# A change to a kernel

A Trainium2 kernel in raw Bass. Each change is traced through the code before it is run; then its result is given, and at the end why.

## The inputs

The reference program's inputs, by name, type and shape:

~~~text
L0_attn_x: float32 [8, 1024, 128]
L0_attn_A_log: float32 [128, 16]
L0_attn_D_param: float32 [128]
L0_attn_Wd: float32 [128, 128]
L0_attn_bd: float32 [128]
L0_attn_WB: float32 [128, 16]
L0_attn_bB: float32 [16]
L0_attn_WC: float32 [128, 16]
L0_attn_bC: float32 [16]
L0_attn_Wr: float32 [128, 4]
L0_attn_br: float32 [4]
L0_attn_up_w: float32 [4, 128, 512]
L0_attn_up_b: float32 [4, 512]
L0_attn_down_w: float32 [4, 512, 128]
L0_attn_down_b: float32 [4, 128]
L0_attn_ln_w: float32 [128]
L0_attn_ln_b: float32 [128]
L0_ffn_w_gate: int32 [384, 128]
L0_ffn_w_up: int32 [384, 128]
L0_ffn_w_down: int32 [128, 384]
~~~

## The kernel

This version passes the check below. Parts that the changes do not touch are left out, as marked.

~~~python
from contextlib import ExitStack
import numpy as np
import concourse.bass as bass
from concourse import mybir
F32 = mybir.dt.float32
F32R = mybir.dt.float32r
BF16 = mybir.dt.bfloat16
I32 = mybir.dt.int32
ALU = mybir.AluOpType
ACT = mybir.ActivationFunctionType
X = mybir.AxisListType.X
NB, L, D = 8, 1024, 128
S = 16
E, F = 4, 512
NF = F // 128
H = 384
NH = H // 128
HALF = 512
NJ = HALF // 128
EPS = 1e-5
INV127 = 1.0 / 127.0
CLIP_B, CLIP_H = 2.0, 100.0
SAFE_B, SAFE_H = 1.98, 90.0
NDECAY = 8
NPROD = 4
FIRST_FULL, LAST_FULL = 3, 6
Y_GROUPS = [(0, 3), (3, 6), (6, 8)]
DE = D + E
PE_STEPS = [
    (0, "B", "y_turn"), (1, "C", "x_turn", 0), (2, "B", "up", 0), (3, "B", "up", 1), (4, "C", "ff_up", 0),
    (5, "B", "down", 0), (7, "C", "ff_down", 0), (8, "B", "up", 2), (9, "B", "down", 1), (10, "P", "z"),
    (11, "P", "bc"), (12, "B", "up", 3), (13, "B", "down", 2), (14, "C", "x_turn", 1), (15, "B", "up", 4),
    (16, "B", "down", 3), (17, "C", "ff_up", 1), (18, "B", "up", 5), (19, "P", "b_turn"), (20, "B", "down", 4),
    (22, "B", "up", 6), (23, "C", "ff_down", 1), (25, "B", "down", 5), (26, "P", "b_spread", 0),
    (27, "P", "b_spread", 1), (27, "B", "up", 7), (28, "B", "down", 6), (30, "B", "down", 7), (31, "P", "flag"),
]
ACT_STEPS = [
    (0, "B", "y_copy"), (1, "B", "router_exp"), (2, "C", "x_high", 0), (2, "B", "silu", 0), (3, "B", "silu", 1),
    (4, "C", "gate", 0), (6, "A", "decay", 1), (8, "B", "silu", 2), (10, "P", "z_copy"), (11, "P", "bc_copy"),
    (12, "B", "silu", 3), (13, "A", "decay", 2), (13, "P", "softplus"), (13, "P", "bc_mid"), (14, "C", "x_high", 1),
    (15, "B", "silu", 4), (17, "C", "gate", 1), (18, "B", "silu", 5), (19, "A", "decay", 3), (22, "B", "silu", 6),
    (23, "P", "x_scaled"), (27, "B", "silu", 7), (28, "P", "decay_bound"), (28, "P", "decay", 0),
]
DVE_STEPS = [
    (1, "B", "router_shift"), (2, "C", "x_low", 0), (2, "C", "stats", 1, 0), (3, "B", "router_pick"),
    (4, "C", "norm", 1, 0), (5, "C", "ff_mul", 0), (7, "B", "weigh", 0), (8, "C", "ff_sum", 0),
    (9, "C", "stats", 1, 1), (10, "C", "norm", 0, 2), (11, "B", "weigh", 1), (12, "C", "norm", 1, 1),
    (14, "B", "weigh", 2), (15, "C", "x_low", 1), (16, "P", "bc_low"), (17, "B", "weigh", 3), (18, "C", "ff_mul", 1),
    (19, "B", "stats", 0, 0), (20, "P", "b_max"), (20, "P", "delta"), (21, "B", "weigh", 4), (22, "B", "norm", 0, 0),
    (24, "C", "ff_sum", 1), (26, "B", "stats", 0, 1), (26, "B", "weigh", 5), (27, "C", "norm", 1, 2),
    (27, "P", "bound", 0), (28, "P", "bound", 1), (28, "B", "norm", 0, 1), (29, "B", "weigh", 6),
    (30, "P", "majorant"), (31, "P", "flag"), (31, "B", "weigh", 7),
]
POOL_STEPS = [
    (3, "C", "rstd", 1, 0), (5, "C", "affine", 1), (8, "B", "mix", 0), (9, "C", "rstd", 0, 2), (10, "C", "rstd", 1, 1),
    (12, "B", "mix", 1), (12, "P", "bc_rest"), (15, "B", "mix", 2), (18, "B", "mix", 3), (20, "B", "rstd", 0, 0),
    (22, "B", "mix", 4), (23, "B", "affine", 0), (25, "C", "rstd", 1, 2), (27, "B", "rstd", 0, 1),
    (27, "B", "mix", 5), (28, "P", "bound_input"), (30, "B", "mix", 6), (31, "B", "mix", 7),
]
FILLS = {
    "z": ["U0", "U1"], "bc": ["U0", "U1"], "up": ["U0", "U1", "U0", "U1"], "ff_up": ["U0", "U1"] * NH,
    "down": ["D"], "ff_down": ["D"], "y_turn": ["T"] * len(Y_GROUPS), "x_turn": ["T"],
    "b_turn": ["T"], "b_spread": ["T"], "flag": ["T"],
}
class Iteration:
    def __init__(self, i):
        full = not isinstance(i, int)
        offset = {"P": 1, "A": 0, "B": -1, "C": -2}
        self.b, self.runs, self.ran = {}, {}, {}
        for stage, d in offset.items():
            self.b[stage] = i + d
            self.runs[stage] = full or 0 <= i + d < NB
            self.ran[stage] = i + d if full else min(max(i + d, 0), NB)
    def tasks(self, steps, step):
        return [t[1:] for t in steps if t[0] == step and self.runs[t[1]]]
    def fills(self, bank, stage, task, k=0):
        before, count = 0, None
        per = {"P": 0, "B": 0, "C": 0}
        for t in PE_STEPS:
            n = sum(x == bank for x in FILLS[t[2]])
            per[t[1]] += n
            if t[1:] == (stage, *task):
                count = before + k + 1
            if self.runs[t[1]]:
                before += n
        assert count is not None
        return sum(per[s] * self.ran[s] for s in per) + count
def ssm_moe_ffn_kernel(nc, xT, x, a_log, d_param, wd, bd, wbc, bbc, wr, br, up_w, up_b, down_w, down_b,
                       ln_w, ln_b, wg, wu, wdn, ident_c, sel_c, rev_c, out):
    ctx = ExitStack()
    with ctx:
        def sb(name, shape, dt=F32):
            return ctx.enter_context(nc.sbuf_tensor(name, shape, dt))
        def pb(name, shape, dt=F32):
            return ctx.enter_context(nc.psum_tensor(name, shape, dt))
        def sem(name):
            return ctx.enter_context(nc.semaphore(name))
# ... lines 98 to 101 left out
        wg_sb = sb("wg_sb", [D, H], F32R)
        wu_sb = sb("wu_sb", [D, H], F32R)
# ... lines 104 to 116 left out
        identb = sb("identb", [128, 128], BF16)
        selcol = sb("selcol", [128, 2 * S])
        sel = sb("sel", [128, 2 * S, 128], BF16)
# ... lines 120 to 140 left out
        delta = sb("delta", [D, L])
        dx = sb("dx", [D, L])
        x_again = sb("x_again", [D, L])
        decay = sb("decay", [D, NDECAY, L])
# ... lines 145 to 157 left out
        weighed = sb("weighed", [128, 2, NJ, D])
# ... lines 159 to 161 left out
        x1h = sb("x1h", [D, HALF], F32R)
        x1l = sb("x1l", [D, HALF], F32R)
        hh = sb("hh", [128, NH, HALF])
# ... lines 165 to 168 left out
        rstd = sb("rstd", [128, 2, NJ])
        psB = pb("psB", [D, L])
        psC = pb("psC", [D, L])
        bank = {n: pb("ps" + n, [128, HALF]) for n in ("U0", "U1", "D", "T")}
        filled = {n: sem(f"filled_{n}") for n in bank}
        drained = {n: sem(f"drained_{n}") for n in bank}
        consts_in = sem("consts_in")
# ... lines 176 to 190 left out
        x_scaled = sem("x_scaled")
# ... lines 192 to 195 left out
        dx_ready = sem("dx_ready")
# ... lines 197 to 200 left out
        state_ready = sem("state_ready")
# ... lines 202 to 206 left out
        router_exp = sem("router_exp")
# ... lines 208 to 212 left out
        x_high = [sem(f"x_high{c}") for c in range(2)]
        def wait(eng, s, value):
            if not isinstance(value, int) or value > 0:
                eng.wait_ge(s, value)
        def wait_apart(eng, s, value):
            eng.wait_ge(consts_in, 16)
            wait(eng, s, value)
        def iterate(eng, body):
            for i in range(-1, FIRST_FULL):
                body(Iteration(i))
            with eng.Fori(FIRST_FULL, LAST_FULL + 1) as i:
                body(Iteration(i))
            for i in range(LAST_FULL + 1, NB + 2):
                body(Iteration(i))
        def half(t, c):
            return t[:, c * HALF:(c + 1) * HALF]
        def by_token(n):
            return bank[n][:, :].rearrange("p (j d) -> p j d", j=NJ)
# ... lines 231 to 253 left out
            def body(it):
                if it.runs["P"]:
                    b = it.b["P"]
                    wait(sp_, x_scaled, 2 * b)
                    wait(sp_, dx_ready, b)
                    sp_.dma_start(xT_sb[:, :], xT[b]).then_inc(xT_in, 16)
                if it.runs["A"]:
                    b = it.b["A"]
                    wait(sp_, prod_ready, S * b)
                    wait(sp_, x_again_in, 16 * b)
                    sp_.dma_start(x_again[:, :], xT[b]).then_inc(x_again_in, 16)
                if it.runs["B"]:
                    b = it.b["B"]
                    for c in range(2):
                        wait(sp_, affine_steps[c], 3 * b)
                        sp_.dma_start(xt[:, c, :, :], x[b].rearrange("(c j p) d -> c p j d", p=128, c=2)[c]
                                      ).then_inc(xt_in[c], 16)
                if it.runs["C"]:
                    b = it.b["C"]
                    for c in range(2):
                        wait(sp_, normed[c], 3 * b + 3)
                        sp_.dma_start(out[b].rearrange("(c j p) d -> c p j d", p=128, c=2)[c], x2[:, c, :, :]
                                      ).then_inc(out_done[c], 16)
# ... lines 277 to 281 left out
        def _(pe):
            def scan_operand(it, s, which):
                b = it.b["A"]
                ps, ready, used = (psB, b_ready, inp_ready) if which == 0 else (psC, c_ready, prod_ready)
                wait(pe, used, S * b + s)
                if which == 0 and s == 0:
                    wait(pe, bc_parts_ready, b + 1)
                for c in range(2):
                    mm = pe.matmul(half(ps, c), sel[:, which * S + s, :], half(bc_parts, c), start=True, stop=True)
                mm.then_inc(ready, 1)
            def fill(it, name, stage, task, k=0):
                wait(pe, drained[name], it.fills(name, stage, task, k) - 1)
            def run(it, stage, name, *args):
                b = it.b[stage]
                task = (name, *args)
                banks = FILLS[name]
                if name in ("z", "bc"):
                    wait(pe, xT_in, 16 * (b + 1))
                    for c in range(2):
                        fill(it, banks[c], stage, task)
                        pe.matmul(bank[banks[c]][:, :], (wd_sb if name == "z" else wbc_sb)[:, :], half(xT_sb, c),
                                  start=True, stop=True).then_inc(filled[banks[c]], 1)
                if name == "b_turn":
                    wait_apart(pe, drained["U1"], it.fills("U1", "P", ("bc",)))
                    fill(it, "T", stage, task)
                    for j in range(2 * NJ):
                        mm = pe.transpose(bank["T"][:, j * 32:j * 32 + 32], bcf[0:32, j * 128:(j + 1) * 128],
                                          ident[0:32, 0:32])
                    mm.then_inc(filled["T"], 1)
                if name == "b_spread":
                    (c,) = args
# ... lines 313 to 319 left out
                if name == "flag":
                    wait(pe, flag_steps, 3 * b + 3)
                    fill(it, "T", stage, task)
                    pe.matmul(bank["T"][0:1, 0:3], ones_col[:, :], over[:, :], start=True, stop=True
                              ).then_inc(filled["T"], 1)
                if name == "y_turn":
                    wait(pe, added, S * (b + 1))
                    for n, (j0, j1) in enumerate(Y_GROUPS):
                        fill(it, "T", stage, task, n)
                        for j in range(j0, j1):
                            mm = pe.matmul(bank["T"][:, (j - j0) * DE:(j - j0 + 1) * DE],
                                           y[:, j * 128:(j + 1) * 128], ident_wr[:, :], start=True, stop=True)
                        mm.then_inc(filled["T"], 1)
                if name == "up":
                    c, e = divmod(args[0], E)
                    for f in range(NF):
                        fill(it, banks[f], stage, task, f // 2)
                        pe.matmul(bank[banks[f]][:, :], up_sb[:, e, f * 128:(f + 1) * 128], half(y, c),
                                  start=True, stop=True).then_inc(filled[banks[f]], 1)
                if name == "down":
                    k = args[0]
                    e = k % E
                    fill(it, "D", stage, task)
                    pe.matmul(bank["D"][:, :], sel[:, 0, :],
                              bias_down[:, e, :, :].rearrange("p j d -> p (j d)"), start=True, stop=False,
                              skip_group_check=True)
                    for u in ("U0", "U1"):
                        wait(pe, drained[u], it.fills(u, "B", ("up", k), 1))
                    for j in range(NJ):
                        for f in range(NF):
                            mm = pe.matmul(bank["D"][:, j * 128:(j + 1) * 128],
                                           hid[:, k % 2, f, j * 128:(j + 1) * 128], down_sb[:, e * NF + f, :],
                                           start=False, stop=(f == NF - 1), skip_group_check=True)
                    mm.then_inc(filled["D"], 1)
                if name == "x_turn":
                    (c,) = args
                    wait(pe, normed[c], 3 * b + 2)
                    fill(it, "T", stage, task)
                    for j in range(NJ):
                        mm = pe.transpose(bank["T"][:, j * 128:(j + 1) * 128], x1[:, c, j, :], ident)
                    mm.then_inc(filled["T"], 1)
                if name == "ff_up":
                    (c,) = args
                    wait(pe, drained["T"], it.fills("T", stage, ("x_turn", c)))
                    for m in range(NH):
                        for u, w in (("U0", wg_sb), ("U1", wu_sb)):
                            fill(it, u, stage, task, m)
                            pe.matmul(bank[u][:, :], w[:, m * 128:(m + 1) * 128], x1h[:, :], start=True, stop=False)
                            pe.matmul(bank[u][:, :], w[:, m * 128:(m + 1) * 128], x1l[:, :], start=False, stop=True
                                      ).then_inc(filled[u], 1)
                if name == "ff_down":
                    (c,) = args
                    wait(pe, drained["U1"], it.fills("U1", stage, ("ff_up", c), NH - 1))
                    fill(it, "D", stage, task)
                    for j in range(NJ):
# ... lines 375 to 379 left out
            def body(it):
                for s in range(S):
                    if it.runs["A"]:
                        if s == 0:
                            scan_operand(it, 0, 0)
                        scan_operand(it, s, 1)
                    for t in it.tasks(PE_STEPS, 2 * s):
                        run(it, *t)
                    if it.runs["A"] and s + 1 < S:
                        scan_operand(it, s + 1, 0)
                    for t in it.tasks(PE_STEPS, 2 * s + 1):
                        run(it, *t)
# ... lines 392 to 395 left out
        def _(act):
# ... lines 397 to 401 left out
            def run(it, stage, name, *args):
# ... lines 403 to 438 left out
                if name == "decay_bound":
                    act.wait_ge(delta_next, b + 1)
                    nc.scalar.activation(amx[:, :], next_delta[:, :], ACT.Exp, scale=a_max[:, 0:1]
                                         ).then_inc(amx_ready, 1)
                if name == "decay":
                    for s in range(4 * args[0], 4 * args[0] + 4):
                        if s == 0:
                            act.wait_ge(delta_next, b + 1)
                        wait(act, state_ready, S * b + s - NDECAY + 1)
                        nc.scalar.activation(decay[:, s % NDECAY, :], next_delta[:, :], ACT.Exp, scale=a_sb[:, s:s + 1]
                                             ).then_inc(decay_ready, 1)
                if name == "y_copy":
                    wait(act, mixed, 8 * b)
                    for n, (j0, j1) in enumerate(Y_GROUPS):
                        act.wait_ge(filled["T"], it.fills("T", "B", ("y_turn",), n))
                        nc.scalar.activation(ytok[:, j0:j1, :].rearrange("p j d -> p (j d)"),
                                             bank["T"][:, 0:(j1 - j0) * DE], ACT.Copy).then_inc(drained["T"], 1)
                if name == "router_exp":
                    act.wait_ge(router_steps, 9 * b + 3)
                    nc.scalar.activation(ex[:, :, :], rs[:, :, :], ACT.Exp).then_inc(router_exp, 1)
                if name == "silu":
                    k = args[0]
                    for f in range(NF):
                        u = FILLS["up"][f]
                        act.wait_ge(filled[u], it.fills(u, "B", ("up", k), f // 2))
                        nc.scalar.activation(hid[:, k % 2, f, :], bank[u][:, :], ACT.Silu,
                                             bias=upb_sb[:, (k % E) * NF + f:(k % E) * NF + f + 1]
                                             ).then_inc(drained[u], 1)
                if name == "x_high":
                    (c,) = args
                    act.wait_ge(filled["T"], it.fills("T", stage, ("x_turn", c)))
                    nc.scalar.activation(x1h[:, :], bank["T"][:, :], ACT.Copy).then_inc(x_high[c], 1)
                if name == "gate":
                    (c,) = args
                    for m in range(NH):
                        act.wait_ge(filled["U0"], it.fills("U0", stage, ("ff_up", c), m))
                        nc.scalar.activation(hh[:, m, :], bank["U0"][:, :], ACT.Silu, scale=INV127
                                             ).then_inc(drained["U0"], 1)
            def body(it):
                for step in range(2 * S):
                    for t in it.tasks(ACT_STEPS, step):
                        run(it, *t)
            iterate(act, body)
        @block.vector
        def _(dve):
            v = nc.vector
            steps = [0]
            def setup(ins):
                steps[0] += 1
                ins.then_inc(setup_dve, 1)
                dve.wait_ge(setup_dve, steps[0])
# ... lines 490 to 515 left out
            def wide(t, n, d):
                return t.rearrange("p (n o) -> p n o", o=1).to_broadcast([128, n, d])
            def fast_input(s):
                v.tensor_tensor(inp[:, :], dx[:, :], psB[:, :], ALU.mult).then_inc(inp_ready, 1)
            def slow_input(b, s):
                dve.wait_ge(x_again_in, 16 * (b + 1))
                v.tensor_tensor(inp[:, :], delta[:, :], psB[:, :], ALU.mult).then_inc(slow_steps, 1)
                dve.wait_ge(slow_steps, 1)
                v.tensor_scalar(inp[:, :], inp[:, :], CLIP_B, -CLIP_B, ALU.min, ALU.max).then_inc(slow_steps, 1)
                dve.wait_ge(slow_steps, 2)
                dve.sem_clear(slow_steps)
                v.tensor_tensor(inp[:, :], inp[:, :], x_again[:, :], ALU.mult).then_inc(inp_ready, 1)
            def slow_scan(s):
                a = decay[:, s % NDECAY, :]
                def step(now, before):
                    if before is None:
                        v.tensor_copy(state[:, now], inp[:, now]).then_inc(slow_steps, 1)
                    else:
                        v.scalar_tensor_tensor(out=state[:, now], in0=a[:, now], scalar=state[:, before],
                                               in1=inp[:, now], op0=ALU.mult, op1=ALU.add).then_inc(slow_steps, 1)
                    dve.wait_ge(slow_steps, 1)
                    v.tensor_scalar(state[:, now], state[:, now], CLIP_H, -CLIP_H, ALU.min, ALU.max
                                    ).then_inc(slow_steps, 1)
                    dve.wait_ge(slow_steps, 2)
                    dve.sem_clear(slow_steps)
                step(slice(0, 1), None)
                with dve.Fori(1, L) as t:
                    step(bass.ds(t, 1), bass.ds(t - 1, 1))
                v.tensor_copy(state[:, L - 1:L], state[:, L - 1:L]).then_inc(state_ready, 1)
            def run(it, stage, name, *args):
# ... lines 546 to 548 left out
                    v.tensor_reduce(bmax[:, :], bank["T"][:, 0:64 * NJ].rearrange("p (j s) -> p j s", s=32)[:, :, 0:S],
                                    X, ALU.max, apply_absolute_value=True).then_inc(drained["T"], 1)
# ... lines 551 to 559 left out
                if name == "bound":
# ... lines 561 to 564 left out
                    v.tensor_tensor_reduce(half(bnd, c), half(next_delta, c), bank["T"][:, :], 1.0, 0.0,
                                           ALU.mult, ALU.max, peak[:, c:c + 1]).then_inc(drained["T"], 1)
                if name == "majorant":
                    dve.wait_ge(amx_ready, b + 1)
                    dve.wait_ge(bnd_ready, 2 * (b + 1))
                    wait(dve, state_ready, S * b)
                    v.tensor_tensor_scan(inp[:, :], amx[:, :], bnd[:, :], 0.0, ALU.mult, ALU.add
                                         ).then_inc(flag_steps, 1)
                    dve.wait_ge(flag_steps, 3 * b + 1)
# ... lines 574 to 577 left out
                if name == "flag":
                    dve.wait_ge(filled["T"], it.fills("T", "P", ("flag",)))
                    v.tensor_reduce(clip_flag[:, :], bank["T"][0:1, 0:3], X, ALU.max).then_inc(drained["T"], 1)
                    dve.wait_ge(drained["T"], it.fills("T", "P", ("flag",)))
                if name == "router_shift":
                    dve.wait_ge(drained["T"], it.fills("T", "B", ("y_turn",), len(Y_GROUPS) - 1))
                    v.tensor_tensor(rs[:, :, :], ytok[:, :, D:DE],
                                    br_sb[:, :].rearrange("p (o e) -> p o e", o=1).to_broadcast([128, 2 * NJ, E]),
                                    ALU.add).then_inc(router_steps, 1)
# ... lines 587 to 607 left out
                if name == "weigh":
                    k = args[0]
                    c, e = divmod(k, E)
                    dve.wait_ge(filled["D"], it.fills("D", "B", ("down", k)))
                    dve.wait_ge(router_steps, 9 * (b + 1))
                    wait(dve, mixed, 8 * b + k - 1)
                    v.tensor_tensor(weighed[:, k % 2, :, :], by_token("D"),
                                    top_w[:, c * NJ:(c + 1) * NJ, e:e + 1].to_broadcast([128, NJ, D]), ALU.mult
                                    ).then_inc(drained["D"], 1)
                if name in ("stats", "ff_sum"):
                    c = args[0]
                    n = 2 if name == "ff_sum" else args[1]
# ... lines 620 to 628 left out
                        v.scalar_tensor_tensor(out=x2[:, c, :, :].rearrange("p j d -> p (j d)"), in0=bank["D"][:, :],
                                               scalar=INV127, in1=x1[:, c, :, :].rearrange("p j d -> p (j d)"),
                                               op0=ALU.mult, op1=ALU.add).then_inc(drained["D"], 1)
# ... lines 632 to 651 left out
                if name == "x_low":
                    (c,) = args
                    dve.wait_ge(x_high[c], b + 1)
                    v.tensor_tensor(x1l[:, :], bank["T"][:, :], x1h[:, :].bitcast(F32), ALU.subtract
                                    ).then_inc(drained["T"], 1)
                if name == "ff_mul":
                    (c,) = args
                    for m in range(NH):
                        dve.wait_ge(drained["U0"], it.fills("U0", stage, ("ff_up", c), m))
                        dve.wait_ge(filled["U1"], it.fills("U1", stage, ("ff_up", c), m))
                        v.scalar_tensor_tensor(out=hh[:, m, :], in0=bank["U1"][:, :], scalar=INV127, in1=hh[:, m, :],
                                               op0=ALU.mult, op1=ALU.mult).then_inc(drained["U1"], 1)
            def body(it):
                b = it.b["A"]
                if it.runs["A"]:
                    dve.wait_ge(parts_ready, b + 1)
                    v.tensor_copy(bc_parts[:, :], parts[:, :]).then_inc(bc_parts_ready, 1)
                    v.tensor_tensor(dx[:, :], next_delta[:, :], xT_sb[:, :], ALU.mult).then_inc(dx_ready, 1)
                    clips = dve.value_load(clip_flag[0:1, 0:1], min_val=0, max_val=128)
                    with dve.If(clips > 0):
                        v.tensor_copy(delta[:, :], next_delta[:, :]).then_inc(slow_steps, 1)
                        dve.wait_ge(slow_steps, 1)
                        dve.sem_clear(slow_steps)
                    with dve.Else():
                        dve.nop()
                    dve.nop()
                for s in range(S):
                    if it.runs["A"]:
                        if s == 0:
                            wait_apart(dve, dx_ready, b + 1)
                        with dve.If(clips > 0):
                            dve.wait_ge(b_ready, S * b + s + 1)
                            slow_input(b, s)
                            dve.wait_ge(decay_ready, S * b + s + 1)
                            dve.wait_ge(inp_ready, S * b + s + 1)
                            slow_scan(s)
                        with dve.Else():
                            dve.wait_ge(b_ready, S * b + s + 1)
                            fast_input(s)
                            dve.wait_ge(decay_ready, S * b + s + 1)
                            dve.wait_ge(inp_ready, S * b + s + 1)
                            v.tensor_tensor_scan(state[:, :], decay[:, s % NDECAY, :], inp[:, :], 0.0, ALU.mult,
                                                 ALU.add).then_inc(state_ready, 1)
                        dve.nop()
                    for t in it.tasks(DVE_STEPS, 2 * s):
                        run(it, *t)
                    if it.runs["A"]:
                        dve.wait_ge(c_ready, S * b + s + 1)
                        dve.wait_ge(state_ready, S * b + s + 1)
                        wait(dve, added, S * b + s - NPROD + 1)
                        v.tensor_tensor(prod[:, s % NPROD, :], state[:, :], psC[:, :], ALU.mult
                                        ).then_inc(prod_ready, 1)
                    for t in it.tasks(DVE_STEPS, 2 * s + 1):
                        run(it, *t)
            iterate(dve, body)
        @block.gpsimd
        def _(pool):
            g = nc.gpsimd
            def run(it, stage, name, *args):
                b = it.b[stage]
                if name == "bc_rest":
                    pool.wait_ge(parts_high, b + 1)
                    wait(pool, parts_ready, b)
                    g.tensor_tensor(rest[:, :], bcf[:, :], parts[:, :], ALU.subtract
                                    ).then_inc(rest_ready, 1)
                if name == "bound_input":
                    pool.wait_ge(x_scaled, 2 * b + 1)
                    for c in range(2):
                        pool.wait_ge(drained["T"], it.fills("T", "P", ("b_spread", c)))
                        g.tensor_tensor(half(bnd, c), half(bnd, c), half(x_abs, c), ALU.mult).then_inc(bnd_ready, 1)
                if name == "mix":
                    k = args[0]
                    c, e = divmod(k, E)
                    dst = moe[:, c, :, :]
                    pool.wait_ge(drained["D"], it.fills("D", "B", ("down", k)))
                    if e == 0:
                        wait(pool, affine_steps[c], 3 * b)
                        pool.wait_ge(drained["T"], it.fills("T", "B", ("y_turn",), c + 1))
                    wait(pool, mixed, 8 * b + k)
                    g.tensor_tensor(dst, ytok[:, c * NJ:(c + 1) * NJ, 0:D] if e == 0 else dst,
                                    weighed[:, k % 2, :, :], ALU.add
                                    ).then_inc(mixed, 1)
                if name == "rstd":
                    c, n = args
                    pool.wait_ge(stats_steps[c], 6 * b + 2 * n + 2)
                    wait(pool, normed[c], 3 * b + n)
                    g.tensor_tensor(rstd[:, c, :], ve[:, c, :], minus_half[:, :], ALU.pow).then_inc(rstd_ready[c], 1)
                if name == "affine":
                    (c,) = args
                    pool.wait_ge(normed[c], 3 * b + 1)
                    flat = moe[:, c, :, :]
                    lw = lnw_sb[:, :].rearrange("p (o d) -> p o d", o=1).to_broadcast([128, NJ, D])
                    lb = lnb_sb[:, :].rearrange("p (o d) -> p o d", o=1).to_broadcast([128, NJ, D])
                    g.tensor_tensor(flat, flat, lw, ALU.mult).then_inc(affine_steps[c], 1)
                    pool.wait_ge(affine_steps[c], 3 * b + 1)
                    g.tensor_tensor(flat, flat, lb, ALU.add).then_inc(affine_steps[c], 1)
                    pool.wait_ge(affine_steps[c], 3 * b + 2)
                    pool.wait_ge(xt_in[c], 16 * (b + 1))
                    g.tensor_tensor(attn[:, c, :, :], flat, xt[:, c, :, :], ALU.add).then_inc(affine_steps[c], 1)
            def body(it):
                b = it.b["A"]
                for s in range(S):
                    for t in it.tasks(POOL_STEPS, 2 * s):
                        run(it, *t)
                    if it.runs["A"]:
                        pool.wait_ge(prod_ready, S * b + s + 1)
                        if s == 0:
                            pool.wait_ge(x_scaled, 2 * (b + 1))
                        wait(pool, added, S * b + s)
                        if s == S - 1 and it.runs["B"]:
                            pool.wait_ge(filled["U1"], it.fills("U1", "B", ("up", 7), 1))
                        g.tensor_tensor((y if s == S - 1 else yacc)[:, :], prod[:, s % NPROD, :],
                                        (xD if s == 0 else yacc)[:, :], ALU.add).then_inc(added, 1)
                    for t in it.tasks(POOL_STEPS, 2 * s + 1):
                        run(it, *t)
# ... lines 767 to 769 left out
def kernel(**inputs):
# ... lines 771 to 778 left out
    sel = np.zeros((128, 2 * S), np.float32)
# ... lines 780 to 794 left out
    feed, args = {}, []
    for name, v in arrays.items():
        v = np.ascontiguousarray(v)
        feed[f"in_{name}"] = v
        args.append(nc.dram_tensor(f"in_{name}", v.shape, mybir.dt.from_np(v.dtype), kind="ExternalInput").ap())
    out = nc.dram_tensor("out", (NB, L, D), F32, kind="ExternalOutput").ap()
# ... lines 801 to 804 left out
~~~

## The check

Each version is built for the chip and then run in the instruction-level simulator with its race detector on. The run must end, and the outputs must be finite and agree with the reference within bounds. A version can fail by a data race, a semaphore race, a deadlock, NaN or inf, wrong values, a read of memory that it has not written, or a refusal by the build. The simulator fills memory that was never written with NaN and refuses most reads of bytes that still belong to an earlier tile.

## Change 1, to the kernel above

~~~diff
--- before.py
+++ after.py
@@ -27,41 +27,50 @@
 Y_GROUPS = [(0, 3), (3, 6), (6, 8)]
 DE = D + E
 PE_STEPS = [
-    (0, "B", "y_turn"), (1, "C", "x_turn", 0), (2, "B", "up", 0), (3, "B", "up", 1), (4, "C", "ff_up", 0),
-    (5, "B", "down", 0), (7, "C", "ff_down", 0), (8, "B", "up", 2), (9, "B", "down", 1), (10, "P", "z"),
-    (11, "P", "bc"), (12, "B", "up", 3), (13, "B", "down", 2), (14, "C", "x_turn", 1), (15, "B", "up", 4),
-    (16, "B", "down", 3), (17, "C", "ff_up", 1), (18, "B", "up", 5), (19, "P", "b_turn"), (20, "B", "down", 4),
-    (22, "B", "up", 6), (23, "C", "ff_down", 1), (25, "B", "down", 5), (26, "P", "b_spread", 0),
-    (27, "P", "b_spread", 1), (27, "B", "up", 7), (28, "B", "down", 6), (30, "B", "down", 7), (31, "P", "flag"),
+    (0, "C", "ff_up", 0), (1, "B", "y_turn"), (2, "B", "up", 0), (3, "B", "up", 1), (3, "C", "ff_down", 0),
+    (4, "B", "down", 0), (5, "B", "down", 1), (8, "B", "up", 2), (9, "B", "up", 3), (10, "P", "z"), (11, "P", "bc"),
+    (12, "B", "down", 2), (13, "B", "down", 3), (14, "P", "b_turn"), (15, "C", "x_turn", 1), (16, "B", "up", 4),
+    (17, "B", "up", 5), (18, "C", "ff_up", 1), (19, "B", "down", 4), (20, "B", "down", 5), (21, "C", "ff_down", 1),
+    (23, "B", "up", 6), (24, "P", "b_spread", 0), (24, "B", "up", 7), (25, "P", "b_spread", 1), (26, "B", "down", 6),
+    (29, "B", "down", 7), (30, "P", "flag"), (30, "B", "x_turn", 0),
 ]
 ACT_STEPS = [
-    (0, "B", "y_copy"), (1, "B", "router_exp"), (2, "C", "x_high", 0), (2, "B", "silu", 0), (3, "B", "silu", 1),
-    (4, "C", "gate", 0), (6, "A", "decay", 1), (8, "B", "silu", 2), (10, "P", "z_copy"), (11, "P", "bc_copy"),
-    (12, "B", "silu", 3), (13, "A", "decay", 2), (13, "P", "softplus"), (13, "P", "bc_mid"), (14, "C", "x_high", 1),
-    (15, "B", "silu", 4), (17, "C", "gate", 1), (18, "B", "silu", 5), (19, "A", "decay", 3), (22, "B", "silu", 6),
-    (23, "P", "x_scaled"), (27, "B", "silu", 7), (28, "P", "decay_bound"), (28, "P", "decay", 0),
+    (0, "C", "gate", 0), (1, "B", "y_copy"), (2, "B", "silu", 0), (3, "B", "silu", 1), (4, "B", "router_exp"),
+    (4, "A", "decay", 4, 9), (8, "B", "silu", 2), (9, "B", "silu", 3), (10, "P", "z_copy"), (11, "P", "bc_copy"),
+    (11, "A", "decay", 9, 12), (12, "P", "softplus"), (14, "P", "bc_mid"), (15, "C", "x_high", 1),
+    (16, "B", "silu", 4), (17, "B", "silu", 5), (18, "C", "gate", 1), (19, "A", "decay", 12, 16),
+    (23, "B", "silu", 6), (24, "B", "silu", 7), (24, "P", "x_scaled"), (25, "P", "decay_bound"),
+    (25, "P", "decay", 0, 4), (30, "B", "x_high", 0),
 ]
 DVE_STEPS = [
-    (1, "B", "router_shift"), (2, "C", "x_low", 0), (2, "C", "stats", 1, 0), (3, "B", "router_pick"),
-    (4, "C", "norm", 1, 0), (5, "C", "ff_mul", 0), (7, "B", "weigh", 0), (8, "C", "ff_sum", 0),
-    (9, "C", "stats", 1, 1), (10, "C", "norm", 0, 2), (11, "B", "weigh", 1), (12, "C", "norm", 1, 1),
-    (14, "B", "weigh", 2), (15, "C", "x_low", 1), (16, "P", "bc_low"), (17, "B", "weigh", 3), (18, "C", "ff_mul", 1),
-    (19, "B", "stats", 0, 0), (20, "P", "b_max"), (20, "P", "delta"), (21, "B", "weigh", 4), (22, "B", "norm", 0, 0),
-    (24, "C", "ff_sum", 1), (26, "B", "stats", 0, 1), (26, "B", "weigh", 5), (27, "C", "norm", 1, 2),
-    (27, "P", "bound", 0), (28, "P", "bound", 1), (28, "B", "norm", 0, 1), (29, "B", "weigh", 6),
-    (30, "P", "majorant"), (31, "P", "flag"), (31, "B", "weigh", 7),
+    (1, "C", "ff_mul", 0), (2, "B", "router_shift"), (2, "C", "stats", 1, 0), (4, "C", "norm", 1, 0),
+    (4, "C", "ff_sum", 0), (5, "B", "router_pick"), (5, "B", "weigh", 0), (6, "B", "weigh", 1),
+    (7, "C", "norm", 0, 2), (9, "C", "stats", 1, 1), (11, "C", "norm", 1, 1), (13, "B", "weigh", 2),
+    (14, "B", "weigh", 3), (15, "P", "b_max"), (16, "P", "bc_low"), (16, "B", "stats", 0, 0), (16, "C", "x_low", 1),
+    (18, "B", "norm", 0, 0), (19, "C", "ff_mul", 1), (20, "P", "delta"), (20, "B", "weigh", 4),
+    (21, "B", "weigh", 5), (22, "C", "ff_sum", 1), (23, "B", "stats", 0, 1), (24, "P", "bound", 0),
+    (25, "C", "norm", 1, 2), (26, "P", "bound", 1), (27, "B", "norm", 0, 1), (27, "B", "weigh", 6),
+    (29, "P", "majorant"), (30, "P", "flag"), (31, "B", "x_low", 0), (31, "B", "weigh", 7),
 ]
 POOL_STEPS = [
-    (3, "C", "rstd", 1, 0), (5, "C", "affine", 1), (8, "B", "mix", 0), (9, "C", "rstd", 0, 2), (10, "C", "rstd", 1, 1),
-    (12, "B", "mix", 1), (12, "P", "bc_rest"), (15, "B", "mix", 2), (18, "B", "mix", 3), (20, "B", "rstd", 0, 0),
-    (22, "B", "mix", 4), (23, "B", "affine", 0), (25, "C", "rstd", 1, 2), (27, "B", "rstd", 0, 1),
-    (27, "B", "mix", 5), (28, "P", "bound_input"), (30, "B", "mix", 6), (31, "B", "mix", 7),
+    (3, "C", "rstd", 1, 0), (5, "C", "rstd", 0, 2), (5, "C", "affine", 1), (7, "B", "mix", 0), (7, "B", "mix", 1),
+    (10, "C", "rstd", 1, 1), (13, "P", "bc_rest"), (14, "B", "mix", 2), (15, "B", "mix", 3), (17, "B", "rstd", 0, 0),
+    (19, "B", "affine", 0), (21, "B", "mix", 4), (22, "B", "mix", 5), (23, "C", "rstd", 1, 2),
+    (24, "B", "rstd", 0, 1), (27, "P", "bound_input"), (28, "B", "mix", 6), (31, "B", "mix", 7),
 ]
-FILLS = {
-    "z": ["U0", "U1"], "bc": ["U0", "U1"], "up": ["U0", "U1", "U0", "U1"], "ff_up": ["U0", "U1"] * NH,
-    "down": ["D"], "ff_down": ["D"], "y_turn": ["T"] * len(Y_GROUPS), "x_turn": ["T"],
-    "b_turn": ["T"], "b_spread": ["T"], "flag": ["T"],
-}
+def banks_of(task):
+    name = task[0]
+    if name in ("z", "bc"):
+        return ["U0", "U1"]
+    if name == "up":
+        return ["U0", "U1"] * (NF // 2)
+    if name == "ff_up":
+        return ["U0", "U1"] * NH
+    if name == "y_turn":
+        return ["T", "D", "T"]
+    if name == "down":
+        return ["T"] if task[1] in (0, 3, 5) else ["D"]
+    return ["D"] if name == "ff_down" else ["T"]
 class Iteration:
     def __init__(self, i):
         full = not isinstance(i, int)
@@ -73,18 +82,18 @@
             self.ran[stage] = i + d if full else min(max(i + d, 0), NB)
     def tasks(self, steps, step):
         return [t[1:] for t in steps if t[0] == step and self.runs[t[1]]]
-    def fills(self, bank, stage, task, k=0):
+    def fills(self, bank, stage=None, task=(), k=0):
         before, count = 0, None
         per = {"P": 0, "B": 0, "C": 0}
         for t in PE_STEPS:
-            n = sum(x == bank for x in FILLS[t[2]])
+            n = sum(x == bank for x in banks_of(t[2:]))
             per[t[1]] += n
             if t[1:] == (stage, *task):
                 count = before + k + 1
             if self.runs[t[1]]:
                 before += n
-        assert count is not None
-        return sum(per[s] * self.ran[s] for s in per) + count
+        assert count is not None or stage is None
+        return sum(per[s] * self.ran[s] for s in per) + (count or 0)
 def ssm_moe_ffn_kernel(nc, xT, x, a_log, d_param, wd, bd, wbc, bbc, wr, br, up_w, up_b, down_w, down_b,
                        ln_w, ln_b, wg, wu, wdn, ident_c, sel_c, rev_c, out):
     ctx = ExitStack()
@@ -214,9 +223,6 @@
         def wait(eng, s, value):
             if not isinstance(value, int) or value > 0:
                 eng.wait_ge(s, value)
-        def wait_apart(eng, s, value):
-            eng.wait_ge(consts_in, 16)
-            wait(eng, s, value)
         def iterate(eng, body):
             for i in range(-1, FIRST_FULL):
                 body(Iteration(i))
@@ -294,7 +300,7 @@
             def run(it, stage, name, *args):
                 b = it.b[stage]
                 task = (name, *args)
-                banks = FILLS[name]
+                banks = banks_of(task)
                 if name in ("z", "bc"):
                     wait(pe, xT_in, 16 * (b + 1))
                     for c in range(2):
@@ -302,8 +308,9 @@
                         pe.matmul(bank[banks[c]][:, :], (wd_sb if name == "z" else wbc_sb)[:, :], half(xT_sb, c),
                                   start=True, stop=True).then_inc(filled[banks[c]], 1)
                 if name == "b_turn":
-                    wait_apart(pe, drained["U1"], it.fills("U1", "P", ("bc",)))
+                    wait(pe, drained["U1"], it.fills("U1", "P", ("bc",)))
                     fill(it, "T", stage, task)
+                    pe.matmul(bank["T"][:, 0:1], identb[:, :], identb[:, 0:1], start=True, stop=True)
                     for j in range(2 * NJ):
                         mm = pe.transpose(bank["T"][:, j * 32:j * 32 + 32], bcf[0:32, j * 128:(j + 1) * 128],
                                           ident[0:32, 0:32])
@@ -325,11 +332,12 @@
                 if name == "y_turn":
                     wait(pe, added, S * (b + 1))
                     for n, (j0, j1) in enumerate(Y_GROUPS):
-                        fill(it, "T", stage, task, n)
+                        t = banks[n]
+                        fill(it, t, stage, task, n // 2)
                         for j in range(j0, j1):
-                            mm = pe.matmul(bank["T"][:, (j - j0) * DE:(j - j0 + 1) * DE],
+                            mm = pe.matmul(bank[t][:, (j - j0) * DE:(j - j0 + 1) * DE],
                                            y[:, j * 128:(j + 1) * 128], ident_wr[:, :], start=True, stop=True)
-                        mm.then_inc(filled["T"], 1)
+                        mm.then_inc(filled[t], 1)
                 if name == "up":
                     c, e = divmod(args[0], E)
                     for f in range(NF):
@@ -339,18 +347,19 @@
                 if name == "down":
                     k = args[0]
                     e = k % E
-                    fill(it, "D", stage, task)
-                    pe.matmul(bank["D"][:, :], sel[:, 0, :],
+                    d = banks[0]
+                    fill(it, d, stage, task)
+                    pe.matmul(bank[d][:, :], sel[:, 0, :],
                               bias_down[:, e, :, :].rearrange("p j d -> p (j d)"), start=True, stop=False,
                               skip_group_check=True)
                     for u in ("U0", "U1"):
                         wait(pe, drained[u], it.fills(u, "B", ("up", k), 1))
                     for j in range(NJ):
                         for f in range(NF):
-                            mm = pe.matmul(bank["D"][:, j * 128:(j + 1) * 128],
+                            mm = pe.matmul(bank[d][:, j * 128:(j + 1) * 128],
                                            hid[:, k % 2, f, j * 128:(j + 1) * 128], down_sb[:, e * NF + f, :],
                                            start=False, stop=(f == NF - 1), skip_group_check=True)
-                    mm.then_inc(filled["D"], 1)
+                    mm.then_inc(filled[d], 1)
                 if name == "x_turn":
                     (c,) = args
                     wait(pe, normed[c], 3 * b + 2)
@@ -360,13 +369,14 @@
                     mm.then_inc(filled["T"], 1)
                 if name == "ff_up":
                     (c,) = args
-                    wait(pe, drained["T"], it.fills("T", stage, ("x_turn", c)))
-                    for m in range(NH):
-                        for u, w in (("U0", wg_sb), ("U1", wu_sb)):
-                            fill(it, u, stage, task, m)
-                            pe.matmul(bank[u][:, :], w[:, m * 128:(m + 1) * 128], x1h[:, :], start=True, stop=False)
-                            pe.matmul(bank[u][:, :], w[:, m * 128:(m + 1) * 128], x1l[:, :], start=False, stop=True
-                                      ).then_inc(filled[u], 1)
+                    wait(pe, drained["T"], it.fills("T", stage, ("x_turn", c)) if c else it.fills("T"))
+                    for n in range(2 * NH):
+                        w, m = (wg_sb, wu_sb)[n // NH], n % NH
+                        u = banks[n]
+                        fill(it, u, stage, task, n // 2)
+                        pe.matmul(bank[u][:, :], w[:, m * 128:(m + 1) * 128], x1h[:, :], start=True, stop=False)
+                        pe.matmul(bank[u][:, :], w[:, m * 128:(m + 1) * 128], x1l[:, :], start=False, stop=True
+                                  ).then_inc(filled[u], 1)
                 if name == "ff_down":
                     (c,) = args
                     wait(pe, drained["U1"], it.fills("U1", stage, ("ff_up", c), NH - 1))
@@ -441,7 +451,7 @@
                     nc.scalar.activation(amx[:, :], next_delta[:, :], ACT.Exp, scale=a_max[:, 0:1]
                                          ).then_inc(amx_ready, 1)
                 if name == "decay":
-                    for s in range(4 * args[0], 4 * args[0] + 4):
+                    for s in range(*args):
                         if s == 0:
                             act.wait_ge(delta_next, b + 1)
                         wait(act, state_ready, S * b + s - NDECAY + 1)
@@ -450,16 +460,17 @@
                 if name == "y_copy":
                     wait(act, mixed, 8 * b)
                     for n, (j0, j1) in enumerate(Y_GROUPS):
-                        act.wait_ge(filled["T"], it.fills("T", "B", ("y_turn",), n))
+                        t = banks_of(("y_turn",))[n]
+                        act.wait_ge(filled[t], it.fills(t, "B", ("y_turn",), n // 2))
                         nc.scalar.activation(ytok[:, j0:j1, :].rearrange("p j d -> p (j d)"),
-                                             bank["T"][:, 0:(j1 - j0) * DE], ACT.Copy).then_inc(drained["T"], 1)
+                                             bank[t][:, 0:(j1 - j0) * DE], ACT.Copy).then_inc(drained[t], 1)
                 if name == "router_exp":
                     act.wait_ge(router_steps, 9 * b + 3)
                     nc.scalar.activation(ex[:, :, :], rs[:, :, :], ACT.Exp).then_inc(router_exp, 1)
                 if name == "silu":
                     k = args[0]
                     for f in range(NF):
-                        u = FILLS["up"][f]
+                        u = banks_of(("up", k))[f]
                         act.wait_ge(filled[u], it.fills(u, "B", ("up", k), f // 2))
                         nc.scalar.activation(hid[:, k % 2, f, :], bank[u][:, :], ACT.Silu,
                                              bias=upb_sb[:, (k % E) * NF + f:(k % E) * NF + f + 1]
@@ -471,9 +482,10 @@
                 if name == "gate":
                     (c,) = args
                     for m in range(NH):
-                        act.wait_ge(filled["U0"], it.fills("U0", stage, ("ff_up", c), m))
-                        nc.scalar.activation(hh[:, m, :], bank["U0"][:, :], ACT.Silu, scale=INV127
-                                             ).then_inc(drained["U0"], 1)
+                        u, nth = f"U{m % 2}", m // 2
+                        act.wait_ge(filled[u], it.fills(u, stage, ("ff_up", c), nth))
+                        nc.scalar.activation(hh[:, m, :], bank[u][:, :], ACT.Silu, scale=INV127
+                                             ).then_inc(drained[u], 1)
             def body(it):
                 for step in range(2 * S):
                     for t in it.tasks(ACT_STEPS, step):
@@ -580,7 +592,7 @@
                     v.tensor_reduce(clip_flag[:, :], bank["T"][0:1, 0:3], X, ALU.max).then_inc(drained["T"], 1)
                     dve.wait_ge(drained["T"], it.fills("T", "P", ("flag",)))
                 if name == "router_shift":
-                    dve.wait_ge(drained["T"], it.fills("T", "B", ("y_turn",), len(Y_GROUPS) - 1))
+                    dve.wait_ge(drained["T"], it.fills("T", "B", ("y_turn",), 1))
                     v.tensor_tensor(rs[:, :, :], ytok[:, :, D:DE],
                                     br_sb[:, :].rearrange("p (o e) -> p o e", o=1).to_broadcast([128, 2 * NJ, E]),
                                     ALU.add).then_inc(router_steps, 1)
@@ -608,12 +620,13 @@
                 if name == "weigh":
                     k = args[0]
                     c, e = divmod(k, E)
-                    dve.wait_ge(filled["D"], it.fills("D", "B", ("down", k)))
+                    (d,) = banks_of(("down", k))
+                    dve.wait_ge(filled[d], it.fills(d, "B", ("down", k)))
                     dve.wait_ge(router_steps, 9 * (b + 1))
                     wait(dve, mixed, 8 * b + k - 1)
-                    v.tensor_tensor(weighed[:, k % 2, :, :], by_token("D"),
+                    v.tensor_tensor(weighed[:, k % 2, :, :], by_token(d),
                                     top_w[:, c * NJ:(c + 1) * NJ, e:e + 1].to_broadcast([128, NJ, D]), ALU.mult
-                                    ).then_inc(drained["D"], 1)
+                                    ).then_inc(drained[d], 1)
                 if name in ("stats", "ff_sum"):
                     c = args[0]
                     n = 2 if name == "ff_sum" else args[1]
@@ -657,10 +670,11 @@
                 if name == "ff_mul":
                     (c,) = args
                     for m in range(NH):
-                        dve.wait_ge(drained["U0"], it.fills("U0", stage, ("ff_up", c), m))
-                        dve.wait_ge(filled["U1"], it.fills("U1", stage, ("ff_up", c), m))
-                        v.scalar_tensor_tensor(out=hh[:, m, :], in0=bank["U1"][:, :], scalar=INV127, in1=hh[:, m, :],
-                                               op0=ALU.mult, op1=ALU.mult).then_inc(drained["U1"], 1)
+                        gate, up = f"U{m % 2}", f"U{(m + NH) % 2}"
+                        dve.wait_ge(drained[gate], it.fills(gate, stage, ("ff_up", c), m // 2))
+                        dve.wait_ge(filled[up], it.fills(up, stage, ("ff_up", c), (m + NH) // 2))
+                        v.scalar_tensor_tensor(out=hh[:, m, :], in0=bank[up][:, :], scalar=INV127, in1=hh[:, m, :],
+                                               op0=ALU.mult, op1=ALU.mult).then_inc(drained[up], 1)
             def body(it):
                 b = it.b["A"]
                 if it.runs["A"]:
@@ -677,16 +691,17 @@
                     dve.nop()
                 for s in range(S):
                     if it.runs["A"]:
-                        if s == 0:
-                            wait_apart(dve, dx_ready, b + 1)
                         with dve.If(clips > 0):
                             dve.wait_ge(b_ready, S * b + s + 1)
+                            dve.wait_ge(dx_ready, b + 1)
                             slow_input(b, s)
                             dve.wait_ge(decay_ready, S * b + s + 1)
                             dve.wait_ge(inp_ready, S * b + s + 1)
                             slow_scan(s)
                         with dve.Else():
                             dve.wait_ge(b_ready, S * b + s + 1)
+                            if s == 0:
+                                dve.wait_ge(dx_ready, b + 1)
                             fast_input(s)
                             dve.wait_ge(decay_ready, S * b + s + 1)
                             dve.wait_ge(inp_ready, S * b + s + 1)
@@ -723,10 +738,11 @@
                     k = args[0]
                     c, e = divmod(k, E)
                     dst = moe[:, c, :, :]
-                    pool.wait_ge(drained["D"], it.fills("D", "B", ("down", k)))
+                    (d,) = banks_of(("down", k))
+                    pool.wait_ge(drained[d], it.fills(d, "B", ("down", k)))
                     if e == 0:
                         wait(pool, affine_steps[c], 3 * b)
-                        pool.wait_ge(drained["T"], it.fills("T", "B", ("y_turn",), c + 1))
+                        pool.wait_ge(drained["T"], it.fills("T", "B", ("y_turn",), 1))
                     wait(pool, mixed, 8 * b + k)
                     g.tensor_tensor(dst, ytok[:, c * NJ:(c + 1) * NJ, 0:D] if e == 0 else dst,
                                     weighed[:, k % 2, :, :], ALU.add
~~~

### Trace

1. The diff, in order.
- Step tables: PE, ACT, DVE and POOL tasks are renumbered. `x_turn 0`, `x_high 0` and `x_low 0` move to stage B. Decay groups become ranges.
- `banks_of` replaces `FILLS`: `y_turn` uses T, D, T; `down` 0, 3 and 5 use T.
- `fills` may be called without a stage.
- `wait_apart` goes. `b_turn` gains a one-column matmul into T.
- `y_turn`, `down`, `y_copy`, `weigh` and `mix` follow the new banks.
- `ff_up`, `gate` and `ff_mul` issue all gates, then all ups, over U0/U1.
- The `dx_ready` wait moves into both branches. `router_shift` and `mix` wait on `y_turn` index 1.

2. `ff_up` banks. n=0..5 gives U0,U1,U0,U1,U0,U1: g0=U0#0, g1=U1#0, g2=U0#1, u0=U1#1, u1=U0#2, u2=U1#2. `gate` uses `U{m%2}` and `m//2`: U0#0, U1#0, U0#1, which match. `ff_mul` takes `(m+NH)%2` and `(m+NH)//2`: U1#1, U0#2, U1#2, which match. At m=2 the wait on U0#1 is already exceeded by u1's drain, but u1's `fill` required g2's drain. Index and order hold.

3. Does `ff_down` see all of `hh`? It waits `drained["U1"]` at index 2, which is u2, the last `ff_mul`. The u1 result comes from an earlier VectorE instruction, and the Trainium skill's TensorE page gives VectorE as strict FIFO. Closed by `it.fills("U1", stage, ("ff_up", c), NH - 1)`.

4. `y_turn` indices. n//2 gives T#0, D#0, T#1. `y_copy` uses the same. `router_shift` waits T#1, the last of three copies on ACT; the D copy is earlier in that FIFO. `mix` at e=0 waits for the same T#1, so groups 0 to 2 are present.

5. `hid` reuse. The PE order is up0, up1, down0, down1, up2, up3, down2, down3, and so on to up6, up7, down6, down7. `silu k` overwrites slot k%2 after up k, which follows down k-2. It holds for k=2, k=5 and k=7. `weighed` is guarded by `wait(dve, mixed, 8 * b + k - 1)`.

6. `x1h`/`x1l` reuse. `x_high 0` waits for `x_turn 0` (PE 30), behind `ff_up 1` (PE 18). Matmuls complete in program order, as the TensorE page says. `ff_up 0` in the next iteration waits `it.fills("T")`, every T fill of earlier iterations, the last of which is `x_turn 0`. The stage-less sum is `per[s] * ran[s]`, so it is exact.

7. `b_turn`: the added matmul writes T column 0 after `fill`, from `identb`, which is bf16 [128,128]. The first transpose, later on the same queue, overwrites columns 0 to 31. Its PSUM destination is legal. The `consts_in` wait that went with `wait_apart` was only a spacer ahead of the real wait, and `drained["U1"]` remains. The `dx_ready` wait stands in both branches before dx or `x_again` products.

8. Decay ranges: 0-3 (P), 4-8, 9-11, 12-15 cover 16. For s=8 ACT waits state 16b+1; for s=15, 16b+8; both come before VectorE needs that decay. For P, s=3: 16(b_A+1)-4 = 16b_A+12, reached at VectorE s=11 (step 22). No cycle.

9. T bank order against the drains: down3 (PE 13), `weigh 3` at DVE 14, `b_turn` (PE 14), `b_max` at DVE 15, `x_turn 1` (PE 15), `x_low 1` at DVE 16, down5, `weigh 5` at DVE 21, `b_spread 0`, `bound 0` at 24, `b_spread 1`, `bound 1` at 26, flag. Drains follow in the same order. In D, down1 follows `ff_sum 0` (DVE 4), and down 7 follows `weigh 6` (DVE 27). These close.

10. VectorE's own waits on itself in the moved tasks. `majorant` moved from step 30 to step 29. Its unchanged lines include:
`wait(dve, state_ready, S * b)` and then `v.tensor_tensor_scan(inp[:, :], amx[:, :], bnd[:, :], ...)`.
It is a stage P task. The head of VectorE's `run` is left out, but `it.fills("T", "P", ("flag",))` and the stage-indexed counters `amx_ready, b + 1` go with `b = it.b[stage]`, as in the printed `run` bodies of PE and Pool. Offset P is 1 and A is 0, so b_P = b_A + 1. The wait asks for 16·b_A + 16 states, that is all sixteen scans of the current A batch.

11. Where is step 29? The body runs, per s: scan s, tasks(2s), prod s, tasks(2s+1). Step 29 is 2·14+1, so it runs after prod 14 and before scan 15. The old step 30 is 2·15, after scan 15 has been issued, where 16 states had been or would be signalled.

12. First trips. i=-1: P runs with b=0, `wait` skips the value 0, and A does not run. i=0: A has b=0 and P has b=1. At s=14 the scans s=0..14 have raised `state_ready` to 15. `majorant` waits for 16. Can anyone else raise it? The printed increments are the fast branch's `tensor_tensor_scan(...).then_inc(state_ready, 1)` and the slow branch's final `tensor_copy`, both on VectorE, once per s. The sixteenth stands behind this wait in the same queue. A middle trip, i=4: 79 against 80. i=6: 111 against 112. The shortfall is always one.

13. Could an earlier wait stop the kernel first? At i=0, B and C do not run, and `amx_ready` at 2 comes from ACT step 25, whose delta is at VectorE step 20. P's `bnd_ready` comes from pool step 27, which is s=13, second half, and needs prod 13, already done. Both are met, so VectorE reaches the `state_ready` wait. PE then stops on the flag matmul (`flag_steps`) and on operands that need `inp_ready`; Pool stops at `prod_ready` 16.

14. Weighing. Banks, indices and reuse all close. The one fault is a VectorE wait for its own later increment, met in iteration 0 on every schedule, whichever branch of the If is taken. The forecast is a hang: VectorE stands at `state_ready` 15, waiting for 16.

Verdict before the run: it deadlocks (chance of passing: 4 in 100).

### Result

The version deadlocked.

~~~text
DeadlockException: Deadlock detected!
simulate(): machine quiescent with 19 timeline(s) still parked — deadlock:
  core 0 I-2687: parked on SemWait { wait: SyncWait { sync_type: semaphore, id: 103, ant_name: Some("filled_T"), wait_mode: sem_ge_imm, wait_value: Some(9), wait_reg: None }, receive_overhead_ns: 8 }
  core 0 I-355: parked on SemWait { wait: SyncWait { sync_type: semaphore, id: 129, ant_name: Some("flag_steps"), wait_mode: sem_ge_imm, wait_value: Some(6), wait_reg: None }, receive_overhead_ns: 12 }
  core 0 I-4502: parked on SemWait { wait: SyncWait { sync_type: semaphore, id: 136, ant_name: Some("state_ready"), wait_mode: sem_ge_imm, wait_value: Some(16), wait_reg: None }, receive_overhead_ns: 7 }
[cut]
~~~

## Trying a fix

Step 12 holds: I-4502 is its state_ready wait for 16; flag_steps 6 and filled_T 9 queue behind. The message is cut. majorant must return to step 30. Waiting for 15 instead would let fast_input(15) overwrite inp with no printed wait on its readers.

~~~diff
--- before.py
+++ after.py
@@ -51,5 +51,5 @@
     (21, "B", "weigh", 5), (22, "C", "ff_sum", 1), (23, "B", "stats", 0, 1), (24, "P", "bound", 0),
     (25, "C", "norm", 1, 2), (26, "P", "bound", 1), (27, "B", "norm", 0, 1), (27, "B", "weigh", 6),
-    (29, "P", "majorant"), (30, "P", "flag"), (31, "B", "x_low", 0), (31, "B", "weigh", 7),
+    (30, "P", "majorant"), (30, "P", "flag"), (31, "B", "x_low", 0), (31, "B", "weigh", 7),
 ]
 POOL_STEPS = [
~~~

At step 30 scan 15 stands ahead of majorant, so state_ready reaches the awaited value. The flag matmul at PE step 30 follows C operand 15, and prod 15 comes only after VectorE's flag, so no circle forms. T drains still go flag, then x_low 0. The remaining risk is a hidden race in the B and C work, which the deadlocked run never reached, or in a left-out wait. Chance of passing: 83 in 100.

The patched version passed the check.

The run confirms the cure in the simulator, not on a chip. Each `majorant` wait keeps its value and stands behind scan 15. The patch gives up the move to step 29. "majorant must return to step 30" is too strong: `S * b - 1` at step 29 also ends the self-wait and keeps scan 14's read of `inp` ahead. That this "would let fast_input(15) overwrite inp" is a guess at left-out lines 574 to 577.

## Why change 1 failed

The deciding rule comes from the code: a queue cannot pass a wait whose only remaining increment stands behind it. Before the change, `(30, "P", "majorant")` stood after scan 15, and that placement protected the wait. A chip would hang too. The Trainium skill's page on debugging hangs lists unsatisfiable semaphore waits as a cause, though no chip run is shown.

The trace in hindsight. The forecast of a hang was right. Steps 10 to 12 decided it. Step 12's later trips recount correctly, but the failing version never reached them.

Step 13 is false in "and on operands that need `inp_ready`". Before PE step 30, psB operand 15 needs `inp_ready` 15 and psC operand 15 needs `prod_ready` 15. Both are met after s=14, so PE stops only at the flag matmul.

Step 10 took b from the left-out head of VectorE's `run`; the parked value confirms it. Step 7's "only a spacer" is a guess about `consts_in`. Steps 3 and 4 lean on FIFO order for completion, and the deadlock settled nothing there. The trace named no second fault, and the check of the patched version showed none.

To carry over. When a task moves in a step table, place it among the increments its own engine issues, and compare every wait on that engine's own semaphores with the count reached at the new place. Include the stage's batch offset in that count.
